# A change to a kernel

A Trainium2 kernel in raw Bass. Each change is traced through the code before it is run; then its result is given, and at the end why.

## The inputs

From the reference program:

~~~python
kernel_name = 'mk_seq_preln_d1_jaxref_r4_f90dc3'
~~~

The reference program's inputs, by name, type and shape:

~~~text
L0_attn_x: float32 [4, 1024, 256]
L0_attn_time_maa_k: float32 [1, 1, 256]
L0_attn_time_maa_v: float32 [1, 1, 256]
L0_attn_time_maa_r: float32 [1, 1, 256]
L0_attn_time_maa_g: float32 [1, 1, 256]
L0_attn_time_decay: float32 [16, 1]
L0_attn_time_faaaa: float32 [16, 1]
L0_attn_Wr: float32 [256, 256]
L0_attn_Wk: float32 [256, 256]
L0_attn_Wv: float32 [256, 256]
L0_attn_Wg: float32 [256, 256]
L0_attn_Wo: float32 [256, 256]
L0_attn_ln_w: float32 [256]
L0_attn_ln_b: float32 [256]
L0_ffn_gate_w: float32 [8, 256]
L0_ffn_w1: float32 [8, 256, 896]
L0_ffn_w2: float32 [8, 896, 256]
L0_ffn_w3: float32 [8, 256, 896]
~~~

## The kernel

This version passes the check below. Parts that the changes do not touch are left out, as marked.

~~~python
from contextlib import ExitStack
import numpy as np
import concourse.bass as bass
from concourse import mybir
F32 = mybir.dt.float32
F32R = mybir.dt.float32r
I32 = mybir.dt.int32
U32 = mybir.dt.uint32
ALU = mybir.AluOpType
ACT = mybir.ActivationFunctionType
AX_X = mybir.AxisListType.X
P = 128
B, T, C = 4, 1024, 256
NTOK = B * T
H = 16
N = C // H
KT = C // P
Q = P
TPS = 2
W = TPS * Q
STEPS = NTOK // W
SPB = T // W
HG = 4
NG = H // HG
GPS = TPS * NG
HGS = NG
# ... lines 27 to 30 left out
E = 8
F = 896
FT = F // P
CAP = T * 2 // E * 5 // 4
SLOTS = B * CAP
# ... lines 36 to 41 left out
RING = 7
ROWS = 3
# ... lines 44 to 69 left out
class At:
# ... lines 71 to 77 left out
    def count(self, per=1, more=0):
        v = per * self.const + more
        return v if self.reg is None else self.reg * per + v
    def wait(self, eng, sem, per=1, more=0):
        v = self.count(per, more)
        if self.reg is None:
            if v > 0:
                eng.wait_ge(sem, v)
        else:
            assert per * (self.least + self.const) + more > 0
            eng.wait_ge(sem, v)
            if eng in At.alone:
                eng.sem_inc(At.alone[eng], 1)
    def valid(self, n):
        return self.reg is not None or 0 <= self.const < n
class Chain:
    def __init__(self, eng, sem):
        self.eng, self.sem, self.n = eng, sem, 0
# ... lines 96 to 103 left out
    def reset(self):
        if self.n:
# ... lines 106 to 112 stand in the diff
        def tensors(ctx):
            def sb(name, shape, dt=F32):
                return ctx.enter_context(nc.sbuf_tensor(name, shape, dt))
            def ps(name, shape):
                return ctx.enter_context(nc.psum_tensor(name, shape, F32))
            return sb, ps
        sems = {}
        def sem(name):
            if name not in sems:
                sems[name] = persist.enter_context(nc.semaphore(name))
            return sems[name]
        At.alone = {nc.sync: sem("sp_waited"), nc.gpsimd: sem("pool_waited")}
        sb, _ = tensors(persist)
        kept = Kept(nc, sb)
        split = [Split(sb, 0)]
        wraw = [sb(f"wraw{k}", [P, NW]) for k in range(2)]
# ... lines 129 to 135 stand in the diff
            split.append(Split(sb2, 1))
            second = phase_b(nc, sb2, ps2, ctx, sem, ident, split, wraw, w1, w2, w3, taken, disp, out, kept)
# ... lines 138 to 184 left out
        self.w2 = sb(f"w2_{k}", [P, FT, 2, C], F32R)
# ... lines 186 to 189 left out
def raw_piece(raw, m, q):
    if m < 2:
        return raw[:, q * WPC:(q + 1) * WPC]
    return raw[:].rearrange("p (f c) -> p f c", c=C)[:, :, q * (C // WP):(q + 1) * (C // WP)]
def expert_views(w1, w3, w2):
    return [w1.rearrange("e (k p) f -> e p k f", p=P), w3.rearrange("e (k p) f -> e p k f", p=P),
            w2.rearrange("e (j p) c -> e p j c", p=P) if w2 is not None else None]
# ... lines 197 to 204 stand in the diff
    lnb_sb = sb("lnb_sb", [P, KT])
    lam_row = sb("lam_row", [P, H])
    lam_ch = sb("lam_ch", [P, KT])
    u_sb = sb("u_sb", [P, H])
# ... lines 209 to 216 left out
    ones = sb("ones", [P, P])
# ... lines 218 to 232 left out
    EH = ST // 2
# ... lines 234 to 237 left out
    var1 = sb("var1", [P, TPS])
    rstd1 = sb("rstd1", [P, TPS])
    shift1 = sb("shift1", [P, TPS])
    xn = sb("xn", [P, TPS, C])
    xT = [sb(f"xT{k}", [P, KT, W + 1]) for k in range(2)]
# ... lines 243 to 256 left out
    zg = sb("zg", [P, KT, W])
    x1 = [sb(f"x1_{k}", [P, TPS, C]) for k in range(2)]
# ... lines 259 to 261 left out
    var2 = sb("var2", [P, TPS])
# ... lines 263 to 269 stand in the diff
    lrec = sb("lrec", [P, TPS])
# ... lines 271 to 273 left out
    before = [sb(f"before{r}", [P, TPS + 1, E]) for r in range(2)]
# ... lines 275 to 277 left out
    slot_i = [sb(f"slot_i{k}", [P, TPS, 2], I32) for k in range(ROWS)]
    pX = ps("pX", [P, KT, W])
    pA = ps("pA", [P, KT, W])
# ... lines 281 to 291 stand in the diff
    x_in = [sem(f"x_in{k}") for k in range(RING)]
    maa_in, late_in, decay_in = sem("maa_in"), sem("late_in"), sem("decay_in")
# ... lines 294 to 297 left out
    xt_done, xT_ready, xcol_ready = sem("xt_done"), sem("xT_ready"), sem("xcol_ready")
# ... lines 299 to 306 left out
    attm_ready, intra_done = [[sem(f"{n}{g}") for g in range(HGS)] for n in ("attm_ready", "intra_done")]
    ysq_ready, ssum_done, yn_ready = sem("ysq_ready"), sem("ssum_done"), sem("yn_ready")
    y_ready, grlog_ready, grstd_ready = sem("y_ready"), sem("grlog_ready"), sem("grstd_ready")
# ... lines 310 to 316 stand in the diff
    taken_ready = sem("taken_ready")
# ... lines 318 to 320 left out
    turned, xh_ready, xl_ready = sem("turned"), sem("xh_ready"), sem("xl_ready")
# ... lines 322 to 328 stand in the diff
    NPIECE, PIECE0 = 3 * WP, 4
    TAIL = STEPS - 1
    def wait(eng, s, n):
        if n > 0:
            eng.wait_ge(s, n)
# ... lines 334 to 339 left out
    early_p3 = [pY[:, :, :].rearrange("p a b -> p (a b)"), early_turned[1]]
    early_cols = slice(EARLY_T.start * P, EARLY_T.stop * P)
    def on_sync(sp):
        def load_x(b):
# ... lines 344 to 356 stand in the diff
            for h in range(2):
                first = e * SLOTS + h * EH * P
                sp.dma_start(disp[first:first + EH * P, :].rearrange("(p t) c -> p (t c)", p=P),
                             empty.rearrange("p t c -> p (t c)")).then_inc(empty_out, 16)
        def first_weights(m):
            if m != 1:
                sp.wait_ge(empty_out, 16 * 2 * E)
            if m == 2:
                sp.wait_ge(wlo_ready, WP)
            sp.dma_start(wraw[m % 2][:].rearrange("p (k f) -> p k f", k=KT if m < 2 else FT),
                         first_w[m][0]).then_inc(w_in[m % 2], 16)
        for b in range(STEPS):
            sp.wait_ge(x1_ready, b + 1)
            sp.dma_start(out_view[b], x1[b % 2][:]).then_inc(x1_out[b % 2], 16)
# ... lines 371 to 374 left out
            if b == EARLY_B + 2:
                for k in range(ROWS):
                    sp.wait_ge(sent[k], SENT * len(range(k, EARLY_B + 1, ROWS)))
                sp.dma_start(kept.xtok[:, EARLY_T, :], early_rows).then_inc(rows_in, 16)
        for k in range(2):
            sp.wait_ge(x1_out[k], 16 * STEPS // 2)
    def on_gpsimd(pool):
        chain = Chain(pool, pool_chain)
# ... lines 383 to 388 left out
        chain.add(nc.gpsimd.affine_select(out=cut_off[:], in_=cut_off[:], compare_op=ALU.is_gt, fill=FAR,
                                          base=0, pattern=[[1, Q]], channel_multiplier=-1))
# ... lines 391 to 414 left out
        def norm(b, ready, mv, nmean, var, rstd, shift, used, out_ready):
            pool.wait_ge(ready, b + 1)
            pool.wait_ge(set_pool, 1)
            chain.add(nc.gpsimd.tensor_scalar(nmean[:], mv[:, :, 0], -1.0, None, ALU.mult))
            chain.link(nc.gpsimd.tensor_scalar(var[:], mv[:, :, 1], LN_EPS, None, ALU.add))
            wait(pool, used, b)
            chain.link(nc.gpsimd.tensor_tensor(rstd[:], var[:], mhalf[:, 0:TPS], ALU.pow))
# ... lines 422 to 431 stand in the diff
                wait(pool, across_done, TPS * b)
                if b == 0:
                    pool.wait_ge(set_act, 3)
                nc.gpsimd.tensor_tensor(
                    r_dec[:].rearrange("p k (t i) -> p k t i", i=Q), rT[:].rearrange("p k (t i) -> p k t i", i=Q),
                    rdecay[:].unsqueeze(2).to_broadcast([P, KT, TPS, Q]), ALU.mult).then_inc(rdec_ready, 1)
        def mixed_g(b):
            if 0 <= b < STEPS:
# ... lines 440 to 446 left out
                nc.gpsimd.tensor_tensor(mixed[3][:], mixed[3][:], xT[b % 2][:, :, 1:], ALU.add).then_inc(mixed_ready[3], 1)
        def weight_low(i):
            if 0 <= i < NPIECE:
                m, q = i // WP, i % WP
                pool.wait_ge(whi_ready, i + 1)
                nc.gpsimd.tensor_tensor(split.piece(1, m, q), raw_piece(wraw[m % 2], m, q), split.piece(0, m, q).bitcast(F32),
                                        ALU.subtract).then_inc(wlo_ready, 1)
        def scatter(b, tiles=range(TPS)):
            if 0 <= b < STEPS:
                r = b % ROWS
                if tiles[0] == 0:
                    if b == 0:
                        pool.wait_ge(empty_out, 16 * 2 * E)
                    wait(pool, sent[r], SENT * (b // ROWS))
                    pool.wait_ge(xn2_ready, b + 1)
# ... lines 462 to 464 left out
                for t in tiles:
                    for k in range(2):
                        nc.gpsimd.indirect_dma_start(
                            disp, bass.IndirectOffsetOnAxis(ap=slot_i[r][:, t, k:k + 1], axis=0),
                            row[r][:, t, :], None,
                            bounds_check=E * SLOTS - 1, oob_is_err=False).then_inc(sent[r], 16)
        def gated(b):
            if 0 <= b < STEPS:
# ... lines 473 to 478 stand in the diff
            nc.gpsimd.tensor_copy(kept.index[:, EARLY_T], kept.xtok[:, EARLY_T, ROW - 1].bitcast(I32)).then_inc(index_early, 1)
        for c in range(-3, TAIL):
# ... lines 481 to 496 left out
            chain.reset()
# ... lines 498 to 506 stand in the diff
        chain.reset()
        early_index()
        norm2(15)
        weight_low(11)
# ... lines 511 to 514 left out
    def on_scalar(act):
        for dst, src in ((lam_row, decay_row), (lam_ch, decay_ch)):
            nc.scalar.dma_start(dst[:], src).then_inc(decay_in, 16)
        act.wait_ge(decay_in, 32)
        nc.scalar.activation(lam_row[:], lam_row[:], ACT.Exp)
        nc.scalar.activation(lam_ch[:], lam_ch[:], ACT.Exp).then_inc(set_act, 1)
        def mask_table():
            act.wait_ge(set_dve, 1)
            nc.scalar.activation(dmask[:], dmask[:], ACT.Exp).then_inc(set_act, 1)
        def decay_tables():
            for k in range(KT):
                nc.scalar.activation(rdecay[:, k, :], colf[:], ACT.Exp, scale=lam_ch[:, k:k + 1])
            nc.scalar.activation(kdecay[:], lam_row[:], ACT.Exp, scale=rest[:, 0:1])
            nc.scalar.activation(sdecay[:], lam_ch[:], ACT.Exp, scale=-float(Q)).then_inc(set_act, 1)
        def normed2(b):
# ... lines 530 to 536 stand in the diff
                ins.then_inc(xn2_ready, 1)
        def receptance(b):
            if 0 <= b < STEPS:
                act.wait_ge(proj_done[0], b + 1)
                wait(act, rdec_ready, b)
                nc.scalar.copy(rT[:], pA[:]).then_inc(rT_ready, 1)
# ... lines 543 to 551 left out
        def key(b):
            if 0 <= b < STEPS:
                act.wait_ge(proj_done[1], b + 1)
# ... lines 555 to 565 stand in the diff
                    act.wait_ge(intra_done[g], TPS * (b + 1))
                wait(act, yn_ready, b)
                nc.scalar.copy(y[:], pY[:]).then_inc(y_ready, 1)
        def square_y(b):
            if 0 <= b < STEPS:
                for g in range(HGS):
                    act.wait_ge(intra_done[g], TPS * (b + 1))
                wait(act, ssum_done, b)
# ... lines 574 to 583 stand in the diff
                act.wait_ge(proj_done[2], b + 1)
                for g in range(HGS):
# ... lines 586 to 591 left out
        def normed1(b):
            if 0 <= b < STEPS:
                act.wait_ge(rstd1_ready, b + 1)
                wait(act, xt_done, b)
                for t in range(TPS):
                    ins = nc.scalar.activation(xn[:, t, :], x_ring[:, b % RING, t, :], ACT.Identity,
                                               scale=rstd1[:, t:t + 1], bias=shift1[:, t:t + 1])
                ins.then_inc(xn_ready, 1)
        def group_log(b):
            if 0 <= b < STEPS:
# ... lines 602 to 605 left out
                nc.scalar.activation(grstd[:], pX[:], ACT.Ln, scale=1.0 / N, bias=gn_eps[:, 0:1]).then_inc(grlog_ready, 1)
        def group_rstd(b):
            if 0 <= b < STEPS:
                act.wait_ge(grlog_ready, b + 1)
                nc.scalar.activation(grstd[:], grstd[:], ACT.Exp, scale=-0.5).then_inc(grstd_ready, 1)
        def weight_high(i):
            if 0 <= i < NPIECE:
                m, q = i // WP, i % WP
                act.wait_ge(w_in[m % 2], 16 * (m // 2 + 1))
                nc.scalar.copy(split.piece(0, m, q), raw_piece(wraw[m % 2], m, q)).then_inc(whi_ready, 1)
        def turned1(b):
            if 0 <= b < STEPS:
# ... lines 618 to 623 stand in the diff
                act.wait_ge(xT_ready, b + 1)
                for k in range(4):
                    wait(act, mixed_ready[k], b)
                nc.scalar.copy(xT[(b + 1) % 2][:, :, 0:1], xT[b % 2][:, :, W:W + 1]).then_inc(xcol_ready, 1)
# ... lines 628 to 632 left out
        def scaled(b):
            if 0 <= b < STEPS:
                act.wait_ge(yn_ready, b + 1)
                if b == 0:
                    act.wait_ge(late_in, 16 * NLATE)
                wait(act, zg_ready, b)
                for k in range(KT):
                    ins = nc.scalar.activation(z[:, k, :], yn[:, k, :], ACT.Identity,
                                               scale=lnw_sb[:, k:k + 1], bias=lnb_sb[:, k:k + 1])
                ins.then_inc(z_ready, 1)
        def early_hi(i):
            act.wait_ge(turned, i + 1)
            nc.scalar.copy(kept.xh[:, i, early_cols], early_turned[i]).then_inc(xh_ready, 1)
        def early_gate(f):
            act.wait_ge(h_done, f + 1)
            wait(act, hid_ready, f - 1)
            nc.scalar.activation(kept.gated[f % 2][:], early_p1[f % 2], ACT.Silu).then_inc(gated_ready, 1)
        def early_hidden_hi(f):
# ... lines 651 to 661 stand in the diff
            normed2(c - 2)
# ... lines 663 to 666 left out
            key(c + 1)
# ... lines 668 to 711 stand in the diff
    def on_vector(dve):
        chain = Chain(dve, dve_chain)
# ... lines 714 to 720 left out
        def decay_logs():
# ... lines 722 to 725 left out
            nc.vector.tensor_tensor(dmask[:], lam_row[:].unsqueeze(2).to_broadcast([P, H, Q]),
                                    lag[:].unsqueeze(1).to_broadcast([P, H, Q]), ALU.mult).then_inc(set_dve, 1)
        def center_v():
            dve.wait_ge(proj_in[2], 16)
            wv4 = WV.rearrange("p k (h n) -> p (k h) n", n=N)
# ... lines 731 to 736 stand in the diff
                                 axis=AX_X).then_inc(set_dve, 1)
# ... lines 738 to 743 left out
        def bonus(half):
            dve.wait_ge(late_in, 16 * NLATE)
# ... lines 746 to 750 left out
        def stats1(b):
            if 0 <= b < STEPS:
                dve.wait_ge(x_in[b % RING], 16 * (b // RING + 1))
# ... lines 754 to 760 left out
        def shifted(b):
            if 0 <= b < STEPS:
                xt = xT[b % 2]
                wait(dve, xcol_ready, b)
                dve.wait_ge(xT_ready, b + 1)
# ... lines 766 to 768 left out
                nc.vector.tensor_tensor(diff[:], xt[:, :, 0:W], xt[:, :, 1:], ALU.subtract).then_inc(diff_ready, 1)
# ... lines 770 to 779 left out
        def decayed_k(b):
            if 0 <= b < STEPS:
# ... lines 782 to 785 left out
                nc.vector.tensor_tensor(k_dec[:].rearrange("p t (h n) -> p t h n", n=N),
                                        p_k.rearrange("p t (h n) -> p t h n", n=N),
                                        kdecay[:].unsqueeze(1).unsqueeze(3).to_broadcast([P, TPS, H, N]),
                                        ALU.mult).then_inc(kdec_ready, 1)
        def mask(b, t, g):
            if 0 <= b < STEPS:
                dve.wait_ge(att_done, TPS * b + t + 1)
                wait(dve, intra_done[g], TPS * b + t)
                nc.vector.tensor_tensor(attm[g][:], pS[:, :, g // 2, g % 2, :], group_mask(g), ALU.mult).then_inc(attm_ready[g], 1)
        def masked_kv(b):
            if 0 <= b < STEPS:
                dve.wait_ge(kv_done, b + 1)
                wait(dve, state_ready, TPS * b)
                nc.vector.tensor_tensor(
                    kvm[:].rearrange("p t c (a n) -> p (t c) a n", a=2), p_kv.rearrange("p t c (a n) -> p (t c) a n", a=2),
                    parity[:].unsqueeze(1).unsqueeze(3).to_broadcast([P, TPS * KT, 2, N]), ALU.mult).then_inc(kvm_ready, 1)
# ... lines 802 to 810 left out
        def state_b(b):
            if 0 <= b < STEPS:
                dve.wait_ge(state_ready, TPS * b + 1)
                dve.wait_ge(across_done, TPS * b + 1)
                if b % SPB == SPB - 1:
                    nc.vector.memset(state[0][:], 0.0).then_inc(state_ready, 1)
                    return
                for k in range(KT):
                    ins = nc.vector.scalar_tensor_tensor(state[0][:, k, :], state[1][:, k, :], sdecay[:, k:k + 1], kvm[:, 1, k, :],
                                                         ALU.mult, ALU.add)
                ins.then_inc(state_ready, 1)
        def normed_y(b):
            if 0 <= b < STEPS:
                dve.wait_ge(grstd_ready, b + 1)
                dve.wait_ge(y_ready, b + 1)
                wait(dve, z_ready, b)
                nc.vector.tensor_tensor(yn[:], y[:], grstd[:], ALU.mult).then_inc(yn_ready, 1)
        def residual(b):
            if 0 <= b < STEPS:
# ... lines 830 to 836 stand in the diff
                wait(dve, rstd2_ready, b)
                for t in range(TPS):
                    chain.add(nc.vector.bn_stats(st2[:, t, :], x1[b % 2][:, t, :]))
                chain.sync()
                for t in range(TPS):
                    ins = nc.vector.bn_aggr(mv2[:, t, :], st2[:, t, :])
# ... lines 843 to 851 stand in the diff
                dve.wait_ge(lexp_ready, b + 1)
                chain.link(nc.vector.reduce_sum(lsum[:], lexp[:], axis=AX_X))
                chain.link(nc.vector.reciprocal(lrec[:], lsum[:]))
                chain.link(nc.vector.tensor_tensor(prob, lexp[:], lrec[:].unsqueeze(2).to_broadcast([P, TPS, E]), ALU.mult))
                for t in range(TPS):
                    chain.add(nc.vector.max(two[:, t, :], prob[:, t, :]))
                chain.sync()
                chain.link(nc.vector.memset(two[:, :, 2:8], -2.0))
                for t in range(TPS):
                    chain.add(nc.vector.match_replace(mark[:, t, :], two[:, t, :], prob[:, t, :], -1.0))
                chain.sync()
                wait(dve, count_done, b - 1)
                chain.link(nc.vector.tensor_scalar(took[b % 2][:], mark[:], 0.0, None, ALU.is_lt))
        def tally(b):
            if 0 <= b < STEPS:
                r = b % 2
                last = b % SPB == SPB - 1
                chain.link(nc.vector.tensor_tensor(before[r][:, 1, :], before[r][:, 0, :], took[r][:, 0, :], ALU.add))
                following = before[r][:, 2, :] if last else before[1 - r][:, 0, :]
                wait(dve, count_done, b)
                nc.vector.tensor_tensor(following, before[r][:, 1, :], took[r][:, 1, :], ALU.add).then_inc(took_ready, 1)
                dve.wait_ge(took_ready, b + 1)
        def slots(b):
            if 0 <= b < STEPS:
# ... lines 876 to 889 left out
                wait(dve, sent[b % ROWS], SENT * (b // ROWS))
                nc.vector.tensor_copy(slot_i[b % ROWS][:], slot_top[:, :, 0:2]).then_inc(slot_ready, 1)
# ... lines 892 to 895 left out
        def early_weight():
            dve.wait_ge(rows_in, 16)
            nc.vector.tensor_scalar(kept.weight[:, EARLY_T], kept.xtok[:, EARLY_T, C], 1.0, None, ALU.mult).then_inc(weight_early, 1)
        def early_hidden(f):
            dve.wait_ge(gated_ready, f + 1)
            wait(dve, hl_ready, f - 1)
            nc.vector.tensor_tensor(kept.hid[f % 2][:], kept.gated[f % 2][:], early_p3[f % 2], ALU.mult).then_inc(hid_ready, 1)
        def early_hidden_lo(f):
            dve.wait_ge(hh_ready, f + 1)
            nc.vector.tensor_tensor(kept.hl[:, f, :], kept.hid[f % 2][:], kept.hh[:, f, :].bitcast(F32),
                                    ALU.subtract).then_inc(hl_ready, 1)
        for c in range(-3, TAIL):
# ... lines 908 to 915 left out
            mask(c, 1, 2)
# ... lines 917 to 928 stand in the diff
            decayed_k(c + 1)
            if c == -1:
                bonus(1)
            best_two(c - 2)
# ... lines 933 to 944 left out
        normed_y(14)
        mask(15, 1, 0)
# ... lines 947 to 996 stand in the diff
            for m in range(KT):
                for c in range(KT):
                    ins = nc.tensor.matmul(dst[:, m, :], w_in_sb[k][:, c, m * P:(m + 1) * P], mixed[k][:, c, :],
# ... lines 1000 to 1052 left out
        def scores(b, t):
            for c in range(KT):
                for d in range(BANDS):
                    band = slice(d * 2 * N, (d + 1) * 2 * N)
                    ins = nc.tensor.matmul(pS[:, d, c], kT[band, c, t * Q:(t + 1) * Q], r_pair[band, c, :, t * Q:(t + 1) * Q],
                                           start=True, stop=True)
# ... lines 1059 to 1065 stand in the diff
        def scores_b(b):
            if 0 <= b < STEPS:
                pe.wait_ge(attm_ready[HGS - 1], TPS * b + 1)
                scores(b, 1)
        def across(b, t):
            if 0 <= b < STEPS:
                wait(pe, state_ready, TPS * b + t)
# ... lines 1073 to 1078 stand in the diff
                        ins = nc.tensor.matmul(pY[band, c, t * Q:(t + 1) * Q], state[t][band, c, :], r_dec[band, c, t * Q:(t + 1) * Q],
                                               start=(t == 0 and c == 0), stop=False, skip_group_check=True)
                ins.then_inc(across_done, 1)
        def within(b, t, g):
            if 0 <= b < STEPS:
                c, e = g // 2, g % 2
                pe.wait_ge(attm_ready[g], TPS * b + t + 1)
# ... lines 1086 to 1090 left out
                ins.then_inc(intra_done[g], 1)
        def group_sums(b):
# ... lines 1093 to 1098 stand in the diff
                    ins = nc.tensor.matmul(pX[:, k, :], blockdiag[:], ysq[:, k, :], start=True, stop=True)
                ins.then_inc(ssum_done, 1)
        def project_o(b):
# ... lines 1102 to 1128 stand in the diff
            if 0 <= b < STEPS:
                r = b % 2
                n = TPS + (b % SPB == SPB - 1)
                pe.wait_ge(took_ready, b + 1)
                pe.wait_ge(attm_ready[HGS - 1], min(TPS * b + 8, TPS * STEPS))
                nc.tensor.matmul(pS[:, 1, 0, 0, 0:n * E], ones[:], before[r][:, 0:n, :].rearrange("p t e -> p (t e)"), start=True, stop=False)
                nc.tensor.matmul(pS[:, 1, 0, 0, 0:TPS * E], tri[:], took[r][:].rearrange("p t e -> p (t e)"),
                                 start=False, stop=True).then_inc(count_done, 1)
# ... lines 1137 to 1146 left out
        def early_up(f):
            if f == 0:
                pe.wait_ge(xl_ready, KT)
                pe.wait_ge(wlo_ready, 2 * WP)
                pe.wait_ge(attm_ready[HGS - 1], TPS * STEPS)
# ... lines 1152 to 1154 left out
            for m, dst in ((0, early_p1[f % 2]), (1, early_p3[f % 2])):
                for kt in range(KT):
                    wcut = slice(kt * F + f * P, kt * F + (f + 1) * P)
                    nc.tensor.matmul(dst, split.up[0][m][:, wcut], kept.xh[:, kt, early_cols], start=(kt == 0), stop=False)
# ... lines 1159 to 1164 stand in the diff
            turn1(c + 1)
            project_g(c)
# ... lines 1167 to 1176 left out
            within(c, 1, 1)
# ... lines 1178 to 1189 stand in the diff
                project_v(c + 1)
# ... lines 1191 to 1200 left out
        within(15, 1, 0)
# ... lines 1202 to 1226 stand in the diff
    return on_sync, on_gpsimd, on_scalar, on_vector, on_tensor
def phase_b(nc, sb, ps, ctx, sem, ident, split, wraw, w1, w2, w3, taken, disp, out, kept):
    xtok, xh, xl, gated, hid = kept.xtok, kept.xh, kept.xl, kept.gated, kept.hid
# ... lines 1230 to 1235 left out
    p1, p3, py, pt = [[banks_in_order[f"{n}{k}"] for k in range(2)] for n in ("p1_", "p3_", "py", "pt")]
# ... lines 1237 to 1244 left out
    sent = [sem(f"sent{k}") for k in range(ROWS)]
# ... lines 1246 to 1249 left out
    TB = 2 * NCH - 1
# ... lines 1251 to 1286 left out
    def bank_of(i, n):
        _, ks, ts = BANKS[i]
        w = len(ts) * P
        src = pt[n % 2][:, 0:len(ks) * w].rearrange("p (k s) -> p k s", k=len(ks))
# ... lines 1291 to 1297 left out
    def on_sync(sp):
# ... lines 1299 to 1305 left out
        def load_weights(e, m):
# ... lines 1307 to 1309 left out
            dst = wraw[k][:].rearrange("p (k f) -> p k f", k=KT if m < 2 else FT)
# ... lines 1311 to 1323 left out
    def on_gpsimd(pool):
# ... lines 1325 to 1350 left out
        def first(e):
# ... lines 1352 to 1382 left out
    def on_scalar(act):
# ... lines 1384 to 1391 left out
        def turn_hi(e, i):
            u = e.const % 2
            src, cut = bank_of(i, TB * u + i)
# ... lines 1395 to 1474 left out
        def first(e):
# ... lines 1476 to 1509 left out
    def on_vector(dve):
        def turn_lo(e, i):
            src, cut = bank_of(i, TB * (e.const % 2) + i)
            e.wait(dve, xh_ready, TB, i + 1)
            nc.vector.tensor_tensor(xl[cut], src, xh[cut].bitcast(F32), ALU.subtract).then_inc(xl_ready, 1)
        def keep_weight(e):
# ... lines 1516 to 1519 left out
            src = xtok[:, :, col] if e.reg is None else xtok[:, :, bass.ds(col, 1)].squeeze(2)
# ... lines 1521 to 1587 left out
        def first(e):
# ... lines 1589 to 1620 left out
    def on_tensor(pe):
        def turn(e, i):
# ... lines 1623 to 1626 left out
            src, _ = bank_of(i, n)
# ... lines 1628 to 1649 left out
        def down(e, t, taken_with=None, skipped=0):
# ... lines 1651 to 1659 left out
            w2, to = split[e.const % 2].w2, py[j % 2]
# ... lines 1661 to 1698 left out
        def first(e):
# ... lines 1700 to 1759 left out
def kernel(**inputs):
# ... lines 1761 to 1765 left out
    att = "L0_attn_"
    arrays = {
        "x": a[att + "x"].reshape(NTOK, C),
        "maa": np.stack([by_channel(a[att + "time_maa_" + k]) for k in "rkvg"], axis=1),
        "decay_row": np.broadcast_to(a[att + "time_decay"].reshape(1, H), (P, H)),
# ... lines 1771 to 1777 stand in the diff
    }
# ... lines 1779 to 1785 left out
~~~

## The check

Each version is built for the chip and then run in the instruction-level simulator with its race detector on. The run must end, and the outputs must be finite and agree with the reference within bounds. A version can fail by a data race, a semaphore race, a deadlock, NaN or inf, wrong values, a read of memory that it has not written, or a refusal by the build. The simulator fills memory that was never written with NaN and refuses most reads of bytes that still belong to an earlier tile.

## Change 1, to the kernel above

~~~diff
--- before.py
+++ after.py
@@ -106,7 +106,7 @@
             self.sync()
             self.eng.sem_inc(self.sem, -self.n)
             self.n = 0
-def build(nc, x, maa, decay_row, decay_ch, u_row, wrT, wkT, wvT, wgT, woT, lnw, lnb, gateT, w1, w2, w3, out):
+def build(nc, x, maa, decay_row, decay_ch, u_row, wrT, wkT, wvT, wgT, woT, wo, lnw, lnb, gateT, w1, w2, w3, out):
     disp = nc.dram_tensor("disp", [E * SLOTS, ROW], F32).ap()
     persist = ExitStack()
     with persist:
@@ -129,7 +129,7 @@
         ident = sb("ident", [P, P])
         taken = sb("taken", [P, E], I32)
         with ExitStack() as ctx:
-            first = phase_a(nc, *tensors(ctx), ctx, sem, ident, x, maa, decay_row, decay_ch, u_row, (wrT, wkT, wvT, wgT, woT),
+            first = phase_a(nc, *tensors(ctx), ctx, sem, ident, x, maa, decay_row, decay_ch, u_row, (wrT, wkT, wvT, wgT, woT, wo),
                             lnw, lnb, gateT, disp, out, split[0], wraw, expert_views(w1, w3, w2), taken, kept)
         with ExitStack() as ctx:
             sb2, ps2 = tensors(ctx)
@@ -197,8 +197,8 @@
 def phase_a(nc, sb, ps, ctx, sem, ident, x, maa, decay_row, decay_ch, u_row, weights, lnw, lnb, gateT, disp, out,
             split, wraw, first_w, taken, kept):
     x_ring = sb("x_ring", [P, RING, TPS, C])
-    w_in_sb = [t[:] for t in kept.w_in_sb] + [sb("w_in_sb4", [P, KT, C])[:]]
-    WV, WO = w_in_sb[2], w_in_sb[4]
+    w_in_sb = [t[:] for t in kept.w_in_sb]
+    WV, WO = w_in_sb[2], sb("w_o", [P, KT, C + E])
     gate_sb = sb("gate_sb", [P, KT, E])
     maa_sb = sb("maa_sb", [P, 4, KT])
     lnw_sb = sb("lnw_sb", [P, KT])
@@ -263,7 +263,10 @@
     rstd2 = sb("rstd2", [P, TPS])
     shift2 = sb("shift2", [P, TPS])
     row = [sb(f"row{k}", [P, TPS, ROW]) for k in range(ROWS)]
-    x2T = sb("x2T", [P, KT, W])
+    std_all = sb("std_all", [P, STEPS, TPS])
+    xg = [sb(f"xg{k}", [P, TPS, E]) for k in range(2)]
+    logit = sb("logit", [P, TPS, E])
+    nbias = sb("nbias", [P, TPS])
     nlmax = sb("nlmax", [P, TPS])
     lexp = sb("lexp", [P, TPS, E])
     lsum = sb("lsum", [P, TPS])
@@ -281,11 +284,12 @@
     pB = ps("pB", [P, KT, W])
     pY = ps("pY", [P, KT, W])
     pS = ps("pS", [P, BANDS, KT, 2, Q])
-    pX_tok = pX[:, :, :].rearrange("p a b -> p (a b)").rearrange("p (t c) -> p t c", t=TPS)
+    p_o = [pX[:, :, :].rearrange("p a b -> p (a b)")[:, 0:C + E], pS[:, 2].rearrange("p k e i -> p (k e i)")[:, 0:C + E]]
+    p_gsum = pY[:, 0, 0:E]
+    p_fold = pY[:, 1, 0:KT * E].rearrange("p (k e) -> p k e", e=E)
     p_logit = pS[:, 0, 0, 0, 0:TPS * E].rearrange("p (t e) -> p t e", t=TPS)
     p_count = pS[:, 1, 0, 0, 0:TPS * E].rearrange("p (t e) -> p t e", t=TPS)
     p_total = pS[:, 1, 0, 0, TPS * E:(TPS + 1) * E]
-    p_x2 = pS[:, 2].rearrange("p k e i -> p k (e i)")
     p_k = pS[:, 3].rearrange("p t e i -> p t (e i)")
     pA_tok = pA[:, :, :].rearrange("p a b -> p (a b)").rearrange("p (t c) -> p t c", t=TPS)
     p_kv = pA[:, 0, 0:TPS * KT * 2 * N].rearrange("p (t c n) -> p t c n", t=TPS, c=KT)
@@ -310,7 +314,9 @@
     z_ready, zg_ready, wo_done = sem("z_ready"), sem("zg_ready"), sem("wo_done")
     x1_ready, stat2_ready, rstd2_ready = sem("x1_ready"), sem("stat2_ready"), sem("rstd2_ready")
     x1_out = [sem(f"x1_out{k}") for k in range(2)]
-    xn2_ready, x2t_done, x2T_ready = sem("xn2_ready"), sem("x2t_done"), sem("x2T_ready")
+    xn2_ready, std_ready, xg_ready = sem("xn2_ready"), sem("std_ready"), sem("xg_ready")
+    gate_in, wo_in, gate_summed, gate_ready = sem("gate_in"), sem("wo_in"), sem("gate_summed"), sem("gate_ready")
+    fold_done, fold_ready, sum_ready, bias_ready = sem("fold_done"), sem("fold_ready"), sem("sum_ready"), sem("bias_ready")
     logit_done, lmax_ready, lexp_ready, took_ready = sem("logit_done"), sem("lmax_ready"), sem("lexp_ready"), sem("took_ready")
     count_done, slot_ready, sent = sem("count_done"), sem("slot_ready"), [sem(f"sent{k}") for k in range(ROWS)]
     dve_chain, pool_chain = sem("dve_chain"), sem("pool_chain")
@@ -322,7 +328,7 @@
     h_done, gated_ready, hid_ready = sem("h_done"), sem("gated_ready"), sem("hid_ready")
     hh_ready, hl_ready = sem("hh_ready"), sem("hl_ready")
     weight_early, index_early = sem("weight_early"), sem("index_early")
-    NLATE = 1 + 4
+    NLATE = 1 + 3
     SENT = 16 * TPS * 2
     x_view = x.rearrange("(s t p) c -> s p t c", t=TPS, p=P)
     out_view = out[0:NTOK, :].rearrange("(s t p) c -> s p t c", t=TPS, p=P)
@@ -344,13 +350,16 @@
             sp.dma_start(x_ring[:, b % RING], x_view[b]).then_inc(x_in[b % RING], 16)
         load_x(0)
         sp.dma_start(maa_sb[:], maa).then_inc(maa_in, 16)
+        sp.dma_start(gate_sb[:], gateT.rearrange("(k p) e -> p k e", p=P)).then_inc(gate_in, 16)
         for k in range(4):
             sp.dma_start(w_in_sb[k], weights[k].rearrange("(k p) c -> p k c", p=P)).then_inc(proj_in[k], 16)
         load_x(1)
-        sp.dma_start(WO, weights[4].rearrange("(k p) c -> p k c", p=P)).then_inc(late_in, 16)
-        for dst, src in ((gate_sb, gateT.rearrange("(k p) e -> p k e", p=P)), (lnw_sb, lnw), (lnb_sb, lnb), (u_sb, u_row)):
+        sp.dma_start(WO[:, :, 0:C], weights[4].rearrange("(k p) c -> p k c", p=P)).then_inc(late_in, 16)
+        for dst, src in ((lnw_sb, lnw), (lnb_sb, lnb), (u_sb, u_row)):
             sp.dma_start(dst[:], src).then_inc(late_in, 16)
-        for b in range(2, RING):
+        load_x(2)
+        sp.dma_start(zg[:], weights[5].rearrange("(k p) c -> p k c", p=P)).then_inc(wo_in, 16)
+        for b in range(3, RING):
             load_x(b)
         sp.wait_ge(set_pool, 3)
         for e in range(E):
@@ -422,10 +431,15 @@
             nc.gpsimd.tensor_tensor(shift[:], nmean[:], rstd[:], ALU.mult).then_inc(out_ready, 1)
         def norm1(b):
             if 0 <= b < STEPS:
+                wait(pool, std_ready, b)
                 norm(b, stat1_ready, mv1, nmean1, var1, rstd1, shift1, xn_ready, rstd1_ready)
+                nc.gpsimd.tensor_tensor(std_all[:, b, :], var1[:], rstd1[:], ALU.mult).then_inc(std_ready, 1)
         def norm2(b):
             if 0 <= b < STEPS:
+                wait(pool, lexp_ready, b)
                 norm(b, stat2_ready, mv2, nmean2, var2, rstd2, shift2, xn2_ready, rstd2_ready)
+                pool.wait_ge(lmax_ready, b + 1)
+                nc.gpsimd.tensor_tensor(nbias[:], nlmax[:], rstd2[:], ALU.mult).then_inc(bias_ready, 1)
         def decayed_r(b):
             if 0 <= b < STEPS:
                 pool.wait_ge(rT_ready, b + 1)
@@ -473,6 +487,8 @@
                 pool.wait_ge(z_ready, b + 1)
                 pool.wait_ge(gT_ready, b + 1)
                 wait(pool, wo_done, b)
+                if b == 0:
+                    pool.wait_ge(fold_done, 1)
                 nc.gpsimd.tensor_tensor(zg[:], z[:], gT[b % 2][:], ALU.mult).then_inc(zg_ready, 1)
         def early_index():
             pool.wait_ge(rows_in, 16)
@@ -498,9 +514,9 @@
         norm2(13)
         gated(14)
         weight_low(10)
+        weight_low(9)
         scatter(12)
         chain.reset()
-        weight_low(9)
         norm2(14)
         gated(15)
         scatter(13)
@@ -530,7 +546,6 @@
             if 0 <= b < STEPS:
                 act.wait_ge(rstd2_ready, b + 1)
                 wait(act, sent[b % ROWS], SENT * (b // ROWS))
-                wait(act, x2t_done, b - 1)
                 for t in range(TPS):
                     ins = nc.scalar.activation(row[b % ROWS][:, t, 0:C], x1[b % 2][:, t, :], ACT.Identity,
                                                scale=rstd2[:, t:t + 1], bias=shift2[:, t:t + 1])
@@ -555,11 +570,15 @@
                 wait(act, att_done, TPS * b)
                 wait(act, kt_done, b)
                 nc.scalar.copy(kT[:], pB[:]).then_inc(kT_ready, 1)
-        def turned2(b):
-            if 0 <= b < STEPS:
-                act.wait_ge(x2t_done, b + 1)
-                wait(act, logit_done, b)
-                nc.scalar.copy(x2T[:], p_x2).then_inc(x2T_ready, 1)
+        def folded():
+            act.wait_ge(fold_done, 1)
+            act.wait_ge(late_in, 16 * NLATE)
+            nc.scalar.copy(WO[:, :, C:C + E], p_fold).then_inc(fold_ready, 1)
+        def keep_logits(b):
+            if 0 <= b < STEPS:
+                act.wait_ge(logit_done, b + 1)
+                wait(act, sum_ready, b - 1)
+                nc.scalar.copy(xg[b % 2][:], p_logit).then_inc(xg_ready, 1)
         def keep_y(b):
             if 0 <= b < STEPS:
                 for g in range(HGS):
@@ -574,10 +593,11 @@
                 nc.scalar.activation(ysq[:], pY[:], ACT.Square).then_inc(ysq_ready, 1)
         def logit_exp(b):
             if 0 <= b < STEPS:
-                act.wait_ge(lmax_ready, b + 1)
+                act.wait_ge(bias_ready, b + 1)
+                act.wait_ge(sum_ready, b + 1)
                 wait(act, took_ready, b)
                 for t in range(TPS):
-                    ins = nc.scalar.activation(lexp[:, t, :], p_logit[:, t, :], ACT.Exp, bias=nlmax[:, t:t + 1])
+                    ins = nc.scalar.activation(lexp[:, t, :], logit[:, t, :], ACT.Exp, scale=rstd2[:, t:t + 1], bias=nbias[:, t:t + 1])
                 ins.then_inc(lexp_ready, 1)
         def value(b):
             if 0 <= b < STEPS:
@@ -618,6 +638,7 @@
                 act.wait_ge(xt_done, b + 1)
                 for k in range(4):
                     wait(act, mixed_ready[k], b - 1)
+                wait(act, logit_done, b - 1)
                 nc.scalar.copy(xT[b % 2][:, :, 1:], pX[:]).then_inc(xT_ready, 1)
         def column(b):
             if 0 <= b < STEPS:
@@ -651,11 +672,13 @@
             act.wait_ge(hid_ready, f + 1)
             nc.scalar.copy(kept.hh[:, f, :], kept.hid[f % 2][:]).then_inc(hh_ready, 1)
         for c in range(-2, TAIL):
-            logit_exp(c - 3)
             group_log(c - 1)
             value(c)
+            if c == 0:
+                folded()
             turned1(c + 1)
             group_rstd(c - 1)
+            logit_exp(c - 2)
             gate(c)
             normed1(c + 2)
             scaled(c - 1)
@@ -668,44 +691,40 @@
             if c == -1:
                 decay_tables()
             square_y(c)
-            turned2(c - 2)
             weight_high(c - 4)
             keep_y(c)
             column(c + 1)
-        logit_exp(12)
+            keep_logits(c + 1)
         group_log(14)
         value(15)
         group_rstd(14)
+        scaled(14)
+        logit_exp(13)
         normed2(13)
-        scaled(14)
         gate(15)
+        square_y(15)
         keep_y(15)
-        square_y(15)
-        turned2(13)
         early_hi(0)
         early_hi(1)
         group_log(15)
-        logit_exp(13)
+        group_rstd(15)
+        scaled(15)
+        logit_exp(14)
         early_gate(0)
-        group_rstd(15)
-        normed2(14)
-        scaled(15)
         early_gate(1)
         early_hidden_hi(0)
-        turned2(14)
+        normed2(14)
+        early_hidden_hi(1)
         early_gate(2)
         weight_high(11)
-        early_hidden_hi(1)
-        logit_exp(14)
+        early_hidden_hi(2)
         early_gate(3)
-        normed2(15)
-        early_hidden_hi(2)
-        turned2(15)
         early_hidden_hi(3)
         logit_exp(15)
         early_gate(4)
+        normed2(15)
+        early_hidden_hi(4)
         early_gate(5)
-        early_hidden_hi(4)
         early_hidden_hi(5)
         early_gate(6)
         early_hidden_hi(6)
@@ -731,6 +750,11 @@
             chain.link(nc.vector.reduce_sum(vmean[:], wv4, axis=AX_X))
             chain.link(nc.vector.tensor_scalar(vmean[:], vmean[:], 1.0 / N, None, ALU.mult))
             nc.vector.tensor_tensor(wv4, wv4, vmean[:].unsqueeze(2).to_broadcast([P, KT * H, N]), ALU.subtract).then_inc(set_dve, 1)
+        def center_gate():
+            dve.wait_ge(gate_summed, 1)
+            for k in range(KT):
+                ins = nc.vector.scalar_tensor_tensor(gate_sb[:, k, :], p_gsum, -1.0 / C, gate_sb[:, k, :], ALU.mult, ALU.add)
+            ins.then_inc(gate_ready, 1)
         def head_parity():
             dve.wait_ge(set_pool, 2)
             nc.vector.reduce_sum(parity[:], blockdiag[:].rearrange("p (m a n) -> p a m n", a=2, n=N)[:, :, :, 0],
@@ -830,7 +854,18 @@
                 dve.wait_ge(wo_done, b + 1)
                 wait(dve, x1_out[b % 2], 16 * (b // 2))
                 wait(dve, xn2_ready, b - 1)
-                nc.vector.tensor_tensor(x1[b % 2][:], x_ring[:, b % RING], pX_tok, ALU.add).then_inc(x1_ready, 1)
+                for t in range(TPS):
+                    ins = nc.vector.tensor_tensor(x1[b % 2][:, t, :], x_ring[:, b % RING, t, :], p_o[t][:, 0:C], ALU.add)
+                ins.then_inc(x1_ready, 1)
+        def logit_sum(b):
+            if 0 <= b < STEPS:
+                dve.wait_ge(xg_ready, b + 1)
+                dve.wait_ge(std_ready, b + 1)
+                wait(dve, lexp_ready, b)
+                for t in range(TPS):
+                    ins = nc.vector.scalar_tensor_tensor(logit[:, t, :], xg[b % 2][:, t, :], std_all[:, b, t:t + 1], p_o[t][:, C:C + E],
+                                                         ALU.mult, ALU.add)
+                ins.then_inc(sum_ready, 1)
         def stats2(b):
             if 0 <= b < STEPS:
                 dve.wait_ge(x1_ready, b + 1)
@@ -843,9 +878,9 @@
                 ins.then_inc(stat2_ready, 1)
         def logit_max(b):
             if 0 <= b < STEPS:
-                dve.wait_ge(logit_done, b + 1)
-                wait(dve, lexp_ready, b)
-                nc.vector.reduce_max(nlmax[:], p_logit, axis=AX_X, negate=True).then_inc(lmax_ready, 1)
+                dve.wait_ge(sum_ready, b + 1)
+                wait(dve, bias_ready, b)
+                nc.vector.reduce_max(nlmax[:], logit[:], axis=AX_X, negate=True).then_inc(lmax_ready, 1)
         def best_two(b):
             if 0 <= b < STEPS:
                 prob = row[b % ROWS][:, :, C:C + E]
@@ -917,12 +952,15 @@
             mask(c, 1, 3)
             state_b(c)
             stats1(c + 3)
+            if c == -3:
+                center_gate()
             mixing(c + 1, 2)
             if c == -1:
                 center_v()
             residual(c - 1)
+            logit_sum(c - 1)
             slots(c - 3)
-            logit_max(c - 2)
+            logit_max(c - 1)
             stats2(c - 1)
             if c == -1:
                 bonus(0)
@@ -947,50 +985,64 @@
         mask(15, 1, 1)
         mask(15, 1, 2)
         mask(15, 1, 3)
+        best_two(13)
+        tally(13)
         slots(12)
         chain.reset()
         residual(14)
+        logit_sum(14)
         early_lo(0)
-        logit_max(13)
         early_lo(1)
+        logit_max(14)
         stats2(14)
-        best_two(13)
-        tally(13)
-        early_hidden(0)
-        normed_y(15)
         slots(13)
         chain.reset()
-        early_hidden_lo(0)
-        early_hidden(1)
-        early_weight()
-        residual(15)
-        logit_max(14)
-        early_hidden(2)
-        stats2(15)
+        normed_y(15)
         best_two(14)
         tally(14)
+        early_hidden(0)
+        residual(15)
+        logit_sum(15)
+        early_hidden(1)
+        logit_max(15)
+        stats2(15)
+        chain.reset()
+        early_hidden_lo(0)
         early_hidden_lo(1)
+        early_hidden(2)
         slots(14)
         chain.reset()
+        early_weight()
+        early_hidden_lo(2)
         early_hidden(3)
-        state_b(15)
-        logit_max(15)
-        early_hidden_lo(2)
+        early_hidden_lo(3)
         best_two(15)
         tally(15)
         early_hidden(4)
+        early_hidden_lo(4)
         slots(15)
         chain.reset()
-        early_hidden_lo(3)
         early_hidden(5)
-        early_hidden_lo(4)
+        early_hidden_lo(5)
         early_hidden(6)
-        early_hidden_lo(5)
         early_hidden_lo(6)
         nc.vector.tensor_tensor(taken[:], base[:], base0[:], ALU.subtract).then_inc(taken_ready, 1)
         dve.wait_ge(taken_ready, 1)
     def on_tensor(pe):
         pe.wait_ge(set_pool, 1)
+        def gate_sums():
+            pe.wait_ge(gate_in, 16)
+            for k in range(KT):
+                ins = nc.tensor.matmul(p_gsum, ones[:], gate_sb[:, k, :], start=(k == 0), stop=(k == KT - 1))
+            ins.then_inc(gate_summed, 1)
+        def fold():
+            pe.wait_ge(wo_in, 16)
+            pe.wait_ge(gate_ready, 1)
+            for m in range(KT):
+                for k in range(KT):
+                    ins = nc.tensor.matmul(p_fold[:, m, :], zg[:, k, m * P:(m + 1) * P], gate_sb[:, k, :],
+                                           start=(k == 0), stop=(k == KT - 1))
+            ins.then_inc(fold_done, 1)
         def project(b, k, dst):
             if b == 0:
                 pe.wait_ge(proj_in[k], 16)
@@ -1059,7 +1111,8 @@
             ins.then_inc(att_done, 1)
         def scores_a(b):
             if 0 <= b < STEPS:
-                wait(pe, lexp_ready, b - 2)
+                wait(pe, xg_ready, b + 1)
+                wait(pe, sum_ready, b - 1)
                 wait(pe, slot_ready, b - 3)
                 pe.wait_ge(kdec_ready, b + 1)
                 scores(b, 0)
@@ -1073,6 +1126,8 @@
                 if t == 0:
                     pe.wait_ge(rdec_ready, b + 1)
                     wait(pe, y_ready, b)
+                    if b == 0:
+                        pe.wait_ge(fold_ready, 1)
                 for c in range(KT):
                     for d in range(BANDS):
                         band = slice(d * 2 * N, (d + 1) * 2 * N)
@@ -1093,6 +1148,7 @@
             if 0 <= b < STEPS:
                 pe.wait_ge(ysq_ready, b + 1)
                 wait(pe, x1_ready, b)
+                wait(pe, sum_ready, b)
                 if b == 0:
                     pe.wait_ge(set_pool, 2)
                 for k in range(KT):
@@ -1102,27 +1158,22 @@
             if 0 <= b < STEPS:
                 pe.wait_ge(zg_ready, b + 1)
                 pe.wait_ge(xT_ready, min(b + 3, STEPS))
-                if b == 0:
-                    pe.wait_ge(late_in, 16 * NLATE)
+                pe.wait_ge(attm_ready[HGS - 1], min(TPS * b + 4, TPS * STEPS))
                 for t in range(TPS):
                     for c in range(KT):
-                        ins = nc.tensor.matmul(pX_tok[:, t, :], zg[:, c, t * Q:(t + 1) * Q], WO[:, c, :],
+                        ins = nc.tensor.matmul(p_o[t], zg[:, c, t * Q:(t + 1) * Q], WO[:, c, :],
                                                start=(c == 0), stop=(c == KT - 1))
                 ins.then_inc(wo_done, 1)
-        def turn2(b):
-            if 0 <= b < STEPS:
-                pe.wait_ge(xn2_ready, b + 1)
-                pe.wait_ge(attm_ready[HGS - 1], min(TPS * b + 6, TPS * STEPS))
+        def logits(b):
+            if 0 <= b < STEPS:
+                pe.wait_ge(xT_ready, b + 1)
+                wait(pe, attm_ready[HGS - 1], TPS * b)
+                wait(pe, xg_ready, b)
+                if b == 0:
+                    pe.wait_ge(gate_ready, 1)
                 for t in range(TPS):
                     for c in range(KT):
-                        ins = nc.tensor.transpose(p_x2[:, c, t * Q:(t + 1) * Q], row[b % ROWS][:, t, c * P:(c + 1) * P], ident[:])
-                ins.then_inc(x2t_done, 1)
-        def logits(b):
-            if 0 <= b < STEPS:
-                pe.wait_ge(x2T_ready, b + 1)
-                for t in range(TPS):
-                    for c in range(KT):
-                        ins = nc.tensor.matmul(p_logit[:, t, :], x2T[:, c, t * Q:(t + 1) * Q], gate_sb[:, c, :],
+                        ins = nc.tensor.matmul(p_logit[:, t, :], xT[b % 2][:, c, 1 + t * Q:1 + (t + 1) * Q], gate_sb[:, c, :],
                                                start=(c == 0), stop=(c == KT - 1))
                 ins.then_inc(logit_done, 1)
         def count(b):
@@ -1159,6 +1210,7 @@
                     nc.tensor.matmul(dst, split.up[0][m][:, wcut], kept.xl[:, kt, early_cols], start=False, stop=False)
                     ins = nc.tensor.matmul(dst, split.up[1][m][:, wcut], kept.xh[:, kt, early_cols], start=False, stop=(kt == KT - 1))
             ins.then_inc(h_done, 1)
+        gate_sums()
         for c in range(-1, TAIL):
             scores_a(c)
             across(c, 0)
@@ -1178,12 +1230,12 @@
             within(c, 1, 2)
             within(c, 1, 3)
             count(c - 3)
-            turn2(c - 2)
             project_o(c - 1)
-            logits(c - 2)
+            logits(c + 1)
             if c == -1:
                 project_v(0)
                 turn_k(0)
+                fold()
             else:
                 turn_k(c + 1)
                 group_sums(c)
@@ -1202,25 +1254,19 @@
         within(15, 1, 1)
         within(15, 1, 2)
         count(12)
-        turn2(13)
         within(15, 1, 3)
         project_o(14)
         early_turn(0)
         early_turn(1)
-        logits(13)
         group_sums(15)
+        count(13)
         early_up(0)
         early_up(1)
-        count(13)
+        project_o(15)
         early_up(2)
-        turn2(14)
-        project_o(15)
-        logits(14)
+        count(14)
         early_up(3)
         early_up(4)
-        count(14)
-        turn2(15)
-        logits(15)
         early_up(5)
         count(15)
         early_up(6)
@@ -1771,7 +1817,7 @@
         "decay_ch": by_channel(np.repeat(a[att + "time_decay"].reshape(H), N)),
         "u_row": np.broadcast_to(a[att + "time_faaaa"].reshape(1, H), (P, H)),
         "wrT": a[att + "Wr"].T, "wkT": a[att + "Wk"].T, "wvT": a[att + "Wv"].T,
-        "wgT": a[att + "Wg"].T, "woT": a[att + "Wo"].T,
+        "wgT": a[att + "Wg"].T, "woT": a[att + "Wo"].T, "wo": a[att + "Wo"],
         "lnw": by_channel(a[att + "ln_w"]), "lnb": by_channel(a[att + "ln_b"]),
         "gateT": a["L0_ffn_gate_w"].T,
         "w1": a["L0_ffn_w1"], "w2": a["L0_ffn_w2"], "w3": a["L0_ffn_w3"],
~~~

### Trace

1. Hunks in order.
 - `build`/`phase_a`: new DRAM input `wo`, passed as `weights[5]`.
 - Buffers: `WO` becomes `w_o` [P,KT,264]. `x2T` goes; `std_all`, `xg`, `logit`, `nbias` arrive.
 - PSUM: `p_o[0]` in pX, `p_o[1]` in pS band 2, `p_gsum` and `p_fold` in pY. `p_x2` goes.
 - Semaphores: `x2t_done`/`x2T_ready` out; gate, `wo_in`, fold, std, xg, sum and bias ones in. `NLATE` 5 to 4.
 - SP: `gate_in` DMA, `wo` into `zg`, `load_x` order.
 - Pool: `std_all`, `nbias`, extra waits, `fold_done` before the first `zg` write, `weight_low(9)` moved.
 - ACT: `normed2` loses a wait; `folded`, `keep_logits`; `logit_exp` reads `logit` and moves from c-3 to c-2, ahead of `normed2`; `turned1` waits on `logit_done`; epilogue reordered.
 - DVE: `center_gate`, `logit_sum`, split `residual`, `logit_max(c-1)`; epilogue reordered.
 - PE: `gate_sums`, `fold`, direct `logits`, new waits; epilogue reordered. `kernel`: the `wo` array.

2. Is the algebra right? `p_gsum` sums the gate over all 256 channels, and `center_gate` computes `gate - sum/C`. With gc centred, the router logit is rstd2 * (x·gc + o·gc). The first term is `std_all` * (xT·gc), where `var1*rstd1` is (var+eps)^0.5, the inverse of the first norm's scale. The second is zg·(WoT·gc), which `fold` builds from `zg[:, k, m*P:...]` holding Wo rows as [out, in]. `nbias = -max * rstd2` matches `scale=rstd2`. The values agree.

3. Who writes the new operands first? `gate_sb` comes under `gate_in`, `zg` under `wo_in`, and `WO[:, :, C:]` by `folded`, which `across(0,0)` waits for through `fold_ready`. `project_o(0)` lost `late_in`, but `folded` waits for it, and `scaled(0)` also does before `z_ready`, hence before `zg_ready`. `gated(0)` waits on `fold_done` before overwriting `zg`. The fill of `ones` lies in left-out lines, so nothing is claimed of it. Each new two-input DVE operation has at most one PSUM tensor input; Pool reads only SBUF. These places close.

4. PSUM: pS has one band of 2*2*128 = 512 fp32 per 2 KiB bank. `logits(c+1)` writes bank 0 after `attm_ready[3] >= 2(c+1)`, when the masks of c are done. `scores_a(c+1)` waits `xg_ready >= c+2`, so its copy is out. `project_o(c-1)` writes bank 2 after `attm_ready >= 2c+2`; `scores_a(c+1)` waits `sum_ready >= c`, which covers `logit_sum(c-1)`. At c=0 the first logits came at c=-1; at c=14 `logits(15)` waits `xT_ready >= 16`. In pX, `group_sums(c)` waits x1 and sum at c. A 264-column output fits a bank. As the Trainium skill says of PSUM, a `first_mm` clears bits bank-wide, but the groups in each of these banks run one after another, so no open sum is lost.

5. Buffer reuse: `xT[b%2]` is overwritten by `turned1(b)` after `logit_done >= b-1`, covering `logits(b-2)`. `xg[b%2]` waits `sum_ready >= b-1`. `logit` waits `lexp_ready >= b`, `nlmax` waits `bias_ready >= b`, and `nbias` and `rstd2` wait `lexp_ready >= b`. All have the right distance.

6. Does moving `logit_exp` make a cycle? In the printed epilogue Pool does `norm2(13)` before `gated(14)`, and ACT does `scaled(14)` before `logit_exp(13)`. `norm2(13)` needs `lexp_ready >= 13`, `stat2_ready` and `lmax_ready >= 14`, all from the c=14 trip. No printed cycle appears. Pool's loop order is left out.

7. The moved `logit_exp` has a dependent: `best_two(b)`. Its first lines are contiguous: `prob = row[b % ROWS][:, :, C:C + E]`, then `dve.wait_ge(lexp_ready, b + 1)`, then the multiply that writes `prob`. It has no wait on `sent`. The row is read by `scatter(b-3)` through `row[r][:, t, :]`, all columns, with `.then_inc(sent[r], 16)`. What orders that DMA read before this write?

8. Before the change: `normed2(b)` ran on ACT in trip b+2 with `wait(act, sent[b % ROWS], SENT * (b // ROWS))`, and `logit_exp(b)` ran in trip b+3, behind it. So `lexp_ready >= b+1` carried the completion of `scatter(b-3)` to DVE. After the change both stand in trip b+2, with `logit_exp(c - 2)` printed before `gate(c)` and `normed2(c - 2)` further down. That carrier is lost.

9. Does another path replace it? Take b=3, row 0, trip c=5, needing sent[0] >= 64 (SENT = 16*2*2) from `scatter(0)`.
 - `bias_ready` comes from `norm2(3)`, whose `used` wait is `xn2_ready >= 3`, i.e. `normed2(2)`. That waited on sent[2] for 64*(2//3) = 0.
 - `residual(4)` waits `xn2_ready >= 3`: the same.
 - `slots(2)` before `best_two(3)` on DVE waits sent[2] at 0; `slots(3)`, which waits sent[0] >= 64, comes a trip later.
 - Pool's own wait on sent[0] >= 64 is in `scatter(3)`, which needs `slot_ready` and `xn2_ready` for b=3 and so is later.
 - SP's wait on `sent` in `on_sync` feeds a DMA of the early rows and no DVE write here.
 Each of these paths falls short.

10. A middle trip, b=9: row 0, needs 192 for `scatter(6)`. `normed2(8)` gives sent[2] >= 128, which is `scatter(5)`; `slots(8)` the same. Last, b=15: row 0 needs 320 for `scatter(12)`. ACT's epilogue has `logit_exp(15)`, `early_gate(4)`, `normed2(15)`, so again the wait comes after; `slots(14)` waits only for sent[2]. Pool issuing the scatter does not help: the Trainium skill's DMA page gives the completion semaphore as the ordering available.

11. Could the columns miss one another? `ROW` is left out, but `prob` is a slice C..C+8 of `row`, and the scatter source is the whole row, so they overlap. The left-out lines of `slots` and `scatter` could hold more waits, yet nothing printed orders this pair.

12. Weighing: arithmetic, banks and first writes close. The unordered pair is likely the DVE write of `prob` against the scatter's read of the same `row` slot, from b=3 on. The timing slack may keep values right, but a detector that looks for ordering should report it. The forecast is a data race on `row`.

Verdict before the run: it fails with a data race (chance of passing: 14 in 100).

### Result

The version failed with a data race.

~~~text
RaceCondition: Single-core race (core 0)
WRITE(row1) without proper synchronization with prior op READ(row1) that updates sent1 to 224, but this WRITE only waited on sent1 >= 192. The prior op is SDMA packets on SWDGE queue 0 (qPoolDynamic) engines 0,1,2,3,4,5,6,7,8,9,10,11,12,13,14,15 (#41 on engine 0).
Prior Instruction I-1033 :  PL DMACopy out=[dt.float32@disp_set:[[265, 10240], [1, 265]]] in=[dt.float32@row1_set:[[530, 128], [1, 265]], dt.int32@slot_i1_set+1:[[4, 128], [1, 1]], R[Pool_val_10239_1031]] queue=qPoolDynamic mode=Copy oob_is_err=False cce_op=AluOpType.bypass single_packet=False ant_dge_precooked=False  update:S[sent1]+=16
Current Instruction I-7153 : DVE TensorTensor wait:S[dve_chain]>=2 out=[dt.float32@row1_set+256:[[530, 128], [265, 2], [1, 8]]] in=[dt.float32@lexp_set:[[16, 128], [1, 16]], dt.float32@lrec_set:[[2, 128], [1, 2], [0, 8]]] op=AluOpType.mult  update:S[dve_chain]++1
~~~

## Trying a fix

Steps 7 to 10 found it: `sent1` at 192 where the `scatter(10)` read raises it to 224 is `best_two(13)` writing `row1`, with `dve_chain>=2` fitting the epilogue. The DVE can itself wait for the count `normed2` uses; placed in `best_two`, this covers loop and epilogue.

~~~diff
--- before.py
+++ after.py
@@ -886,4 +886,5 @@
                 prob = row[b % ROWS][:, :, C:C + E]
                 dve.wait_ge(lexp_ready, b + 1)
+                wait(dve, sent[b % ROWS], SENT * (b // ROWS))
                 chain.link(nc.vector.reduce_sum(lsum[:], lexp[:], axis=AX_X))
                 chain.link(nc.vector.reciprocal(lrec[:], lsum[:]))
~~~

For b=13 the wait asks `sent1 >= 256`, all four DMAs of `scatter(10)`. That scatter needs only `slots(10)`, so no cycle appears, and `scatter(b)` raises the count only after `slots(b)`. A remaining risk is `best_two(13)` now standing before `slots(12)`, whose left-out lines might read single buffers such as `mark` or `two`. `count(13)` still follows `slots(12)` through `group_sums(15)`. A pass is more likely than not. Chance of passing: 77 in 100.

The patched version passed the check.

The run confirms that the added wait closes the race, with no deadlock and values in bounds; it was not run on a chip. It cures the fault and keeps the change; the write of `prob` can no longer overlap the old scatter. The forecast says `scatter(10)` "needs only `slots(10)`", but `pool.wait_ge(xn2_ready, b + 1)` and its own `sent` wait stand there too. That it waits for `slots(10)` at all rests on left-out lines.

## Why change 1 failed

The deciding rule is that a write over a DMA's source must be ordered after the DMA's reads; that the full completion count shows the data landed, and so those reads finished, comes from the Trainium skill's DMA page. Nothing printed orders the write of `prob` in `best_two(13)` after those of `scatter(10)` in any other way. Before the change, `normed2(13)` took that wait on ACT ahead of `logit_exp(13)`, and `lexp_ready` carried it to DVE. On a chip, a late scatter could send the new block's probabilities in the old block's rows; the hazard is real, though no run on a chip has shown wrong values.

The trace in hindsight. Steps 7 and 8 decided it. Step 9's statement that SP's wait feeds "no DVE write here" is right for its own b=3, and false for the DVE code as a whole: `early_weight` on DVE does `dve.wait_ge(rows_in, 16)` and writes `kept.weight`, and it stands before `best_two(15)`. Step 10's last trip therefore rests on `EARLY_B`, which is left out: if it is 12 or more, SP waits for `sent[0]` >= 64*5 = 320, exactly what b=15 needs. The reported b=13 is untouched, since `early_weight` comes after `best_two(13)`. Step 12's "from b=3 on" is too wide: `best_two(3)` to `best_two(12)` ran on DVE before the reported write without a report, and the message names one pair, in the epilogue. It also settles step 11's overlap: row width 265, write at 256 to 263. The patched version puts the wait where it holds for each of these blocks.

To carry over. When a change moves an instruction ahead of a neighbour on the same engine, list the waits it inherited from that neighbour. Then check each later writer that relied on its semaphore for the release of a buffer, such as one that an outgoing DMA still reads.
